# Giving each image of a pair its own reciprocal-deviation buffer in the fused convolution and linear-attention kernel

A Trainium2 kernel in raw Bass, reviewed for correctness before it was run.

## The reference

~~~python
import numpy as np
import jax
import jax.numpy as jnp
def _softmax(x, axis=-1):
    return jax.nn.softmax(x, axis=axis)
def _gelu(x):
    return jax.nn.gelu(x, approximate=True)
def _silu(x):
    return jax.nn.silu(x)
def _sigmoid(x):
    return jax.nn.sigmoid(x)
def _layernorm(x, axis=-1, eps=1e-05):
    m = jnp.mean(x, axis=axis, keepdims=True)
    v = jnp.var(x, axis=axis, keepdims=True)
    return (x - m) / jnp.sqrt(v + eps)
def _scatter_add(tgt, idx, src, axis=0):
    return tgt.at[idx].add(src)
def _segment_sum(src, seg, n):
    return jax.ops.segment_sum(src, seg, n)
kernel_name = 'mk_conv_seq_d2_conv_nchw128_r2_b4e403'
def setup_inputs(seed: int=0):
    np.random.seed(seed)
    _w = jnp.asarray
    def _rec_inputs():
        import jax
        import jax.numpy as jnp
        _gk = jax.random.key(seed)
        x = -0.000125 + 0.9999 * jax.random.normal(jax.random.fold_in(_gk, 1), (16, 64, 64, 64), jnp.float32)
        return x
    x = _rec_inputs()
    def _L0_conv_setup():
        import jax, jax.numpy as jnp
        import numpy as np
        from jax import lax
        H_STEP = 1.0 / 3.0
        N_STEPS = 3
        def _conv(x, w):
            return lax.conv_general_dilated(x, w, window_strides=(1, 1), padding='SAME', dimension_numbers=('NCHW', 'OIHW', 'NCHW'))
        key = jax.random.key(seed)
        ks = jax.random.split(key, 5)
        B, C, H, W = (16, 64, 64, 64)
        fan_in = C * 9
        return {'x': jax.random.normal(ks[0], (B, C, H, W), dtype=jnp.float32), 'w1': jax.random.normal(ks[1], (C, C, 3, 3), dtype=jnp.float32) * (2.0 / fan_in) ** 0.5, 'b1': jax.random.normal(ks[2], (C,), dtype=jnp.float32) * 0.01, 'w2': jax.random.normal(ks[3], (C, C, 3, 3), dtype=jnp.float32) * (2.0 / fan_in) ** 0.5, 'b2': jax.random.normal(ks[4], (C,), dtype=jnp.float32) * 0.01}
    _L0_conv_all = _L0_conv_setup()
    _L0_conv_in = {k: v for k, v in _L0_conv_all.items() if k in ('w1', 'b1', 'w2', 'b2')}
    del _L0_conv_all
    def _L1_conv_setup():
        import jax, jax.numpy as jnp
        import numpy as np
        MIDC = 64
        HEADS = 8
        HEADC = MIDC // HEADS
        EPS = 1e-05
        def _ln(t, w, b):
            m = t.mean(-1, keepdims=True)
            s = jnp.std(t, axis=-1, ddof=1, keepdims=True)
            return w * ((t - m) / (s + EPS)) + b
        key = jax.random.key(seed)
        ks = jax.random.split(key, 8)
        B, C, H, W = (8, MIDC, 128, 128)
        s = 1.0 / np.sqrt(C)
        x = jax.random.normal(ks[0], (B, C, H, W), dtype=jnp.float32)
        qkv_w = jax.random.normal(ks[1], (3 * C, C), dtype=jnp.float32) * s
        o1_w = jax.random.normal(ks[2], (C, C), dtype=jnp.float32) * s
        o2_w = jax.random.normal(ks[3], (C, C), dtype=jnp.float32) * s
        kln_w = 1.0 + 0.1 * jax.random.normal(ks[4], (HEADS, 1, HEADC), dtype=jnp.float32)
        kln_b = 0.1 * jax.random.normal(ks[5], (HEADS, 1, HEADC), dtype=jnp.float32)
        vln_w = 1.0 + 0.1 * jax.random.normal(ks[6], (HEADS, 1, HEADC), dtype=jnp.float32)
        vln_b = 0.1 * jax.random.normal(ks[7], (HEADS, 1, HEADC), dtype=jnp.float32)
        return {'x': x, 'qkv_w': qkv_w, 'o1_w': o1_w, 'o2_w': o2_w, 'kln_w': kln_w, 'kln_b': kln_b, 'vln_w': vln_w, 'vln_b': vln_b}
    _L1_conv_all = _L1_conv_setup()
    _L1_conv_in = {k: v for k, v in _L1_conv_all.items() if k in ('qkv_w', 'o1_w', 'o2_w', 'kln_w', 'kln_b', 'vln_w', 'vln_b')}
    del _L1_conv_all
    return {'x': x, 'L0_conv_w1': _L0_conv_in['w1'], 'L0_conv_b1': _L0_conv_in['b1'], 'L0_conv_w2': _L0_conv_in['w2'], 'L0_conv_b2': _L0_conv_in['b2'], 'L1_conv_qkv_w': _L1_conv_in['qkv_w'], 'L1_conv_o1_w': _L1_conv_in['o1_w'], 'L1_conv_o2_w': _L1_conv_in['o2_w'], 'L1_conv_kln_w': _L1_conv_in['kln_w'], 'L1_conv_kln_b': _L1_conv_in['kln_b'], 'L1_conv_vln_w': _L1_conv_in['vln_w'], 'L1_conv_vln_b': _L1_conv_in['vln_b']}
def reference(x, L0_conv_w1, L0_conv_b1, L0_conv_w2, L0_conv_b2, L1_conv_qkv_w, L1_conv_o1_w, L1_conv_o2_w, L1_conv_kln_w, L1_conv_kln_b, L1_conv_vln_w, L1_conv_vln_b):
    import jax
    import jax.numpy as jnp
    def _L0_conv_ref(x, w1, b1, w2, b2):
        import jax, jax.numpy as jnp
        import numpy as np
        from jax import lax
        H_STEP = 1.0 / 3.0
        N_STEPS = 3
        def _conv(x, w):
            return lax.conv_general_dilated(x, w, window_strides=(1, 1), padding='SAME', dimension_numbers=('NCHW', 'OIHW', 'NCHW'))
        for _ in range(N_STEPS):
            t = jax.nn.relu(_conv(x, w1) + b1[None, :, None, None])
            x = x + H_STEP * (_conv(t, w2) + b2[None, :, None, None])
        return jax.nn.relu(x)
    def _L1_conv_ref(x, qkv_w, o1_w, o2_w, kln_w, kln_b, vln_w, vln_b):
        import jax, jax.numpy as jnp
        import numpy as np
        MIDC = 64
        HEADS = 8
        HEADC = MIDC // HEADS
        EPS = 1e-05
        def _ln(t, w, b):
            m = t.mean(-1, keepdims=True)
            s = jnp.std(t, axis=-1, ddof=1, keepdims=True)
            return w * ((t - m) / (s + EPS)) + b
        B, C, H, W = x.shape
        hc = C // HEADS
        N = H * W
        qkv = jnp.einsum('oc,bchw->bhwo', qkv_w, x)
        qkv = qkv.reshape(B, N, HEADS, 3 * hc).transpose(0, 2, 1, 3)
        q, k, v = jnp.split(qkv, 3, axis=-1)
        k = _ln(k, kln_w, kln_b)
        v = _ln(v, vln_w, vln_b)
        kv = jnp.einsum('bhnd,bhne->bhde', k, v) / N
        o = jnp.einsum('bhnd,bhde->bhne', q, kv)
        o = o.transpose(0, 2, 1, 3).reshape(B, H, W, C).transpose(0, 3, 1, 2)
        ret = o + x
        u = jnp.einsum('oc,bchw->bohw', o1_w, ret)
        u = jax.nn.gelu(u, approximate=False)
        u = jnp.einsum('oc,bchw->bohw', o2_w, u) + x
        return jax.nn.gelu(u, approximate=False)
    def _gn(v, G=32, eps=1e-05):
        B_, C_, H_, W_ = v.shape
        g = v.reshape(B_, G, C_ // G, H_, W_)
        m = jnp.mean(g, axis=(2, 3, 4), keepdims=True)
        s = jnp.var(g, axis=(2, 3, 4), keepdims=True)
        return ((g - m) / jnp.sqrt(s + eps)).reshape(v.shape)
    def _ln_c(v, eps=1e-06):
        m = jnp.mean(v, axis=1, keepdims=True)
        s = jnp.var(v, axis=1, keepdims=True)
        return (v - m) / jnp.sqrt(s + eps)
    def _ln_t(v, eps=1e-05):
        m = jnp.mean(v, axis=-1, keepdims=True)
        s = jnp.var(v, axis=-1, keepdims=True)
        return (v - m) / jnp.sqrt(s + eps)
    def _to_tokens(v):
        B_, C_, H_, W_ = v.shape
        return v.reshape(B_, C_, H_ * W_).transpose(0, 2, 1)
    def _from_tokens(t, like):
        B_, C_, H_, W_ = like.shape
        return t.transpose(0, 2, 1).reshape(B_, C_, H_, W_)
    x = _L0_conv_ref(x, L0_conv_w1, L0_conv_b1, L0_conv_w2, L0_conv_b2)
    x = _L1_conv_ref(x, L1_conv_qkv_w, L1_conv_o1_w, L1_conv_o2_w, L1_conv_kln_w, L1_conv_kln_b, L1_conv_vln_w, L1_conv_vln_b)
    return x
_drawn_inputs = setup_inputs
def setup_inputs(seed=0):
    import zlib
    import numpy as np
    out = dict(_drawn_inputs(seed))
    spreads = {}
    factors = {'L0_conv_b1': 8.0, 'L0_conv_b2': 8.0}
    for name, (base, spread) in spreads.items():
        noise = np.random.default_rng([zlib.crc32(name.encode()), seed]).standard_normal(out[name].shape)
        drawn = base * np.exp(spread * noise) if base else spread * noise
        out[name] = jnp.asarray(drawn.astype(out[name].dtype))
    for name, factor in factors.items():
        out[name] = (out[name] * factor).astype(out[name].dtype)
    return out
~~~

## The kernel before

This version failed with a data race:

~~~text
RaceCondition: Single-core race (core 0)
READ(rstd) without proper synchronization with prior op WRITE(rstd) which is Activation instruction #1162, but this READ is only synchronized with Activation instructions through #1161.
Prior Instruction I-1432 : ACT Activation wait:S[squares_summed]>=124 out=[dt.float32@rstd_set:[[512, 128], [1, 256]]] in=[dt.float32@variance_set:[[512, 128], [1, 256]], 0, 0.14285714285714285, 0] func=ActivationFunctionType.Sqrt  update:S[std_ready]++1
Current Instruction I-3033 : DVE TensorTensor wait:S[rstd_ready]>=29 out=[dt.float32@kv_set+1040:[[4160, 128], [65, 8], [1, 64]]] in=[dt.float32@kv_set+1040:[[4160, 128], [65, 8], [1, 64]], dt.float32@rstd_set+128:[[512, 128], [1, 64], [0, 8]]] op=AluOpType.mult  update:S[normalised]++1
~~~

~~~python
import concourse.bass as bass
from concourse import mybir
from contextlib import ExitStack
F32 = mybir.dt.float32
F32R = mybir.dt.float32r
ALU = mybir.AluOpType
ACT = mybir.ActivationFunctionType
AX = mybir.AxisListType
IMAGES, CH, ROWS, COLS = 16, 64, 64, 64
P = 2 * CH
PAIRS = IMAGES // 2
GROUPS = ROWS // 2
SKEWED = GROUPS + 1
PIX = GROUPS * COLS
STEPS = 3
H_STEP = 1.0 / 3.0
K = 3
PADDED = COLS + 2
BANK = 512
HEADS, HD = 8, 8
KV = 2 * CH
LN_EPS = 1e-5
ONE = CH + 1
BLOCKS = PIX // P
PER_BANK = BANK // (2 * KV)
PROJ = BLOCKS // PER_BANK
PX_BANK = 2 * PER_BANK
TAILS = PIX // BANK
SIZES = ((7, 7, 7, 6, 6), (8, 8, 8, 8))
SLOTS = [(k, k % 2, (k // 2) % 2, k // 4) for k in range(4 * STEPS)]
CHUNKS = [(slot, img, conv, step, sum(SIZES[conv][:n]), size)
          for slot, img, conv, step in SLOTS for n, size in enumerate(SIZES[conv])]
NC = len(CHUNKS)
SLOT_END = [sum(c[0] <= slot for c in CHUNKS) for slot in range(len(SLOTS))]
CONV_BANKS = 3
RING = 4
assert NC % CONV_BANKS == 0
X_SPLIT = {46: (0, 0), 47: (0, 1), 48: (1, 0), 49: (1, 1)}
PROJECT, DEVIATION, INVERT, NORMALISE, OUTER, FOLD, UP, DOWN = (
    "project", "deviation", "invert", "normalise", "outer", "fold", "up", "down")
def steps(kind, img, *numbers):
    return [(kind, img, k) for k in numbers]
EARLY = {50: steps(PROJECT, 0, 0, 1, 2),
         51: steps(PROJECT, 0, 3, 4, 5) + steps(DEVIATION, 0, 0),
         52: steps(PROJECT, 0, 6, 7) + steps(DEVIATION, 0, 1) + steps(INVERT, 0, 0),
         53: steps(INVERT, 0, 1)}
LATE = {n: [] for n in range(NC)}
for _k in range(PROJ):
    LATE[_k // 2] += steps(NORMALISE, 0, _k)
    LATE[_k // 2 + 1] += steps(OUTER, 0, _k)
    LATE[_k + 5] += steps(PROJECT, 1, _k)
for _half in range(2):
    LATE[9 + 4 * _half] += steps(DEVIATION, 1, _half)
    LATE[10 + 4 * _half] += steps(INVERT, 1, _half)
for _k in range(PROJ):
    _gap = 12 + _k // 2 + _k // 4
    LATE[_gap] += steps(NORMALISE, 1, _k)
    LATE[_gap + 1] += steps(OUTER, 1, _k)
for _k in range(4):
    LATE[5 + _k] += steps(FOLD, 0, _k)
    LATE[18 + _k] += steps(FOLD, 1, _k)
for _img, _at in ((0, 17), (1, 22)):
    for _c in range(TAILS):
        LATE[_at + _c] += steps(UP, _img, _c)
    for _c in range(TAILS):
        LATE[_at + 1 + _c] += steps(DOWN, _img, _c)
EARLY_LAST = {50: steps(PROJECT, 0, 0, 1, 2, 3),
              51: steps(PROJECT, 0, 4, 5, 6, 7) + steps(DEVIATION, 0, 0, 1),
              52: steps(INVERT, 0, 0) + steps(PROJECT, 1, 0, 1),
              53: steps(INVERT, 0, 1) + steps(NORMALISE, 0, 0, 1) + steps(PROJECT, 1, 2, 3)}
LAST = (steps(PROJECT, 1, 4, 5) + steps(NORMALISE, 0, 2, 3) + steps(OUTER, 0, 0, 1, 2, 3) + steps(DEVIATION, 1, 0)
        + steps(PROJECT, 1, 6, 7) + steps(NORMALISE, 0, 4, 5, 6, 7) + steps(OUTER, 0, 4, 5, 6, 7)
        + steps(DEVIATION, 1, 1) + steps(INVERT, 1, 0) + steps(FOLD, 0, 0) + steps(NORMALISE, 1, 0)
        + steps(FOLD, 0, 1) + steps(NORMALISE, 1, 1) + steps(FOLD, 0, 2) + steps(INVERT, 1, 1) + steps(FOLD, 0, 3)
        + steps(NORMALISE, 1, 2) + steps(UP, 0, 0) + steps(NORMALISE, 1, 3, 4) + steps(UP, 0, 1)
        + steps(NORMALISE, 1, 5) + steps(DOWN, 0, 0) + steps(NORMALISE, 1, 6) + steps(UP, 0, 2)
        + steps(NORMALISE, 1, 7) + steps(DOWN, 0, 1) + steps(OUTER, 1, *range(PROJ)) + steps(FOLD, 1, 0)
        + steps(UP, 0, 3) + steps(FOLD, 1, 1) + steps(DOWN, 0, 2) + steps(FOLD, 1, 2) + steps(DOWN, 0, 3)
        + steps(FOLD, 1, 3) + steps(UP, 1, 0, 1) + steps(DOWN, 1, 0) + steps(UP, 1, 2) + steps(DOWN, 1, 1)
        + steps(UP, 1, 3) + steps(DOWN, 1, 2, 3))
def ring_uses(early, late):
    return [s for part in (early, late) for s in sum(part.values(), []) if s[0] in (PROJECT, UP, DOWN)]
RING_USES = ring_uses(EARLY, LATE)
RING_LAST = ring_uses(EARLY_LAST, {0: LAST})
assert sorted(RING_USES) == sorted(RING_LAST)
assert len(RING_USES) % RING == 0
def i_is(i, value):
    return isinstance(i, int) and i == value
def conv_attention_kernel(nc, x, w1, b1, w2, b2, qkv_w, o1_w, o2_w, kln_w, kln_b, vln_w, vln_b, out):
    x_v = x.rearrange("(i k) c (j p) w -> i k p c j w", k=2, p=2)
    out_v = out.rearrange("(i k) c (j p) w -> i k p c j w", k=2, p=2)
    ctx = ExitStack()
    with ctx:
        def sb(name, shape, dt=F32):
            return ctx.enter_context(nc.sbuf_tensor(name, shape, dt))
        def sem(name):
            return ctx.enter_context(nc.semaphore(name))
        def pair_of(name, shape, dt=F32):
            return [sb(f"{name}{k}", shape, dt) for k in range(2)]
        x_in_both = sb("x_in", [P, BLOCKS * 2 * 2 * ONE])
        x_in = [x_in_both[:, PIX * k:PIX * (k + 1)].rearrange("p (j w) -> p j w", w=COLS) for k in range(2)]
        x_res = pair_of("x_res", [P, GROUPS, COLS])
        x_hi = pair_of("x_hi", [P, GROUPS, PADDED], F32R)
        x_lo = pair_of("x_lo", [P, GROUPS, PADDED], F32R)
        t_hi = pair_of("t_hi", [P, SKEWED, PADDED], F32R)
        t_lo = pair_of("t_lo", [P, SKEWED, PADDED], F32R)
        drain = [sb(f"drain{k}", [P, BANK]) for k in range(CONV_BANKS)]
        f = pair_of("f", [P, PIX])
        f_hi = pair_of("f_hi", [P, PIX], F32R)
        f_lo = pair_of("f_lo", [P, PIX], F32R)
        kv = sb("kv", [P, BLOCKS * 2 * 2, ONE])
        kv_last = x_in_both[:, :].rearrange("p (g c) -> p g c", c=ONE)
        squares = pair_of("squares", [P, BANK])
        variance = sb("variance", [P, PROJ, BANK // HD])
        rstd = sb("rstd", [P, PROJ, BANK // HD])
        g = pair_of("g", [P, BANK])
        g_hi = pair_of("g_hi", [P, BANK], F32R)
        g_lo = pair_of("g_lo", [P, BANK], F32R)
        y = [sb(f"y{k}", [P, BANK]) for k in range(4)]
        w_hi = sb("w_hi", [P, 2 * 2 * K, P], F32R)
        w_lo = sb("w_lo", [P, 2 * 2 * K, P], F32R)
        kvw_hi = sb("kvw_hi", [P, 2 * KV], F32R)
        kvw_lo = sb("kvw_lo", [P, 2 * KV], F32R)
        gw_hi = pair_of("gw_hi", [P, P], F32R)
        gw_lo = pair_of("gw_lo", [P, P], F32R)
        o2_hi = sb("o2_hi", [P, P], F32R)
        o2_lo = sb("o2_lo", [P, P], F32R)
        b1_col = sb("b1_col", [P, 1])
        b2_col = sb("b2_col", [P, 1])
        b2_third = sb("b2_third", [P, 1])
        ident = sb("ident", [P, P])
        ident2 = sb("ident2", [CH, 2, CH])
        head_mask = sb("head_mask", [CH, HEADS, HD])
        k_affine = sb("k_affine", [ONE, CH])
        v_affine = sb("v_affine", [ONE, CH])
        ln_cols = sb("ln_cols", [CH, 2])
        q_w = sb("q_w", [ONE, CH])
        o1_t = sb("o1_t", [CH, CH])
        outer_sb = sb("outer_sb", [ONE, ONE])
        half_affine = sb("half_affine", [ONE, CH])
        kv_head = sb("kv_head", [ONE, CH])
        mix = sb("mix", [CH, 2, CH])
        w_raw = [f[k][0:CH, 0:CH * K * K] for k in range(2)]
        w_taps = [f[k][0:CH, 1024:1024 + K * (K + 2) * CH].rearrange("o (x s c) -> o x s c", x=K, s=K + 2)
                  for k in range(2)]
        kv_rows = squares[0][:, 0:CH]
        kv_rows2 = squares[0][:, 0:2 * CH].rearrange("o (r c) -> o r c", r=2)
        o_rows = squares[1][0:CH, 0:2 * CH].rearrange("o (r c) -> o r c", r=2)
        o1_rows = squares[1][0:CH, 2 * CH:3 * CH]
        kvw_sum = g[0][:, 0:KV // HD]
        kvw_mean = g[0][:, 64:64 + KV // HD]
        kvw_centred = g[1][:, 0:KV]
        banks = [ctx.enter_context(nc.psum_tensor(f"bank{k}", [P, BANK], F32)) for k in range(8)]
        conv_ps = banks[0:CONV_BANKS]
        ring_ps = banks[CONV_BANKS:CONV_BANKS + RING]
        small_ps = banks[7]
        outer_ps = small_ps[0:ONE, 0:ONE]
        half_ps = small_ps[0:ONE, 128:128 + CH]
        head_ps = small_ps[0:CH, 192:192 + CH]
        mix_ps = small_ps[0:CH, 256:256 + CH]
        gw_ps = small_ps[:, 320:320 + CH]
        w_in = [sem(f"w_in{k}") for k in range(2)]
        biases_in = sem("biases_in")
        rest_in = sem("rest_in")
        zeroed = sem("zeroed")
        ident_made = sem("ident_made")
        consts_made = sem("consts_made")
        taps_ready = sem("taps_ready")
        transposed = sem("transposed")
        w_hi_written = sem("w_hi_written")
        setup_step = sem("setup_step")
        weights_split = sem("weights_split")
        conv_ready = sem("conv_ready")
        drained = sem("drained")
        edge_cleared = sem("edge_cleared")
        residual_added = sem("residual_added")
        final_relu = sem("final_relu")
        hi_written = sem("hi_written")
        conv_out = sem("conv_out")
        x_loaded = [[sem(f"x_loaded{k}_{half}") for half in range(2)] for k in range(2)]
        x_hi_split = sem("x_hi_split")
        x_split = sem("x_split")
        proj_ready = sem("proj_ready")
        proj_taken = sem("proj_taken")
        squares_summed = sem("squares_summed")
        std_ready = sem("std_ready")
        std_eps = sem("std_eps")
        rstd_ready = sem("rstd_ready")
        normalised = sem("normalised")
        small_ready = sem("small_ready")
        gw_hi_written = sem("gw_hi_written")
        small_taken = sem("small_taken")
        up_ready = sem("up_ready")
        gelu_done = sem("gelu_done")
        g_split = sem("g_split")
        down_ready = sem("down_ready")
        down_added = sem("down_added")
        y_ready = sem("y_ready")
        stored = [sem(f"stored{k}") for k in range(4)]
        def w_ps(xx):
            return ring_ps[xx][:, 0:2 * P].rearrange("p (s o) -> p s o", s=2)
        block = ctx.enter_context(nc.Block())
        REST_DMAS = 3 + 3 + 4
        TAPS_AT, TRANSPOSE_AT, SPLIT_AT = {0: 1, 5: 2}, {1: 1, 6: 2}, {2: 1, 8: 2}
        @block.sync
        def _(sp):
            def load_half(i, k, half):
                groups = slice(16 * half, 16 * half + 16)
                for p in range(2):
                    sp.dma_start(x_in[k][CH * p:CH * p + CH, groups, :], x_v[i, k, p][:, groups, :]
                                 ).then_inc(x_loaded[k][half], 16)
            for half in range(2):
                load_half(0, 0, half)
            for p in range(2):
                sp.dma_start(b1_col[CH * p:CH * p + CH, :], b1.rearrange("(c a) -> c a", a=1)).then_inc(biases_in, 16)
                sp.dma_start(b2_col[CH * p:CH * p + CH, :], b2.rearrange("(c a) -> c a", a=1)).then_inc(biases_in, 16)
            for half in range(2):
                load_half(0, 1, half)
            sp.dma_start(w_raw[1], w2.rearrange("o c y x -> o (c y x)")).then_inc(w_in[1], 16)
            qkv_v = qkv_w.rearrange("(h t d) c -> t h d c", h=HEADS, t=3)
            for t, rows in enumerate((q_w[0:CH, :], kv_rows[0:CH, :], kv_rows[CH:P, :])):
                sp.dma_start(rows, qkv_v[t]).then_inc(rest_in, 16)
            sp.dma_start(o1_rows, o1_w).then_inc(rest_in, 16)
            for r in range(2):
                sp.dma_start(o_rows[:, r, :], o2_w).then_inc(rest_in, 16)
            for k, (w, b, mat) in enumerate(((kln_w, kln_b, k_affine), (vln_w, vln_b, v_affine))):
                sp.dma_start(ln_cols[:, k:k + 1], w.rearrange("h a d -> (h d) a")).then_inc(rest_in, 16)
                sp.dma_start(mat[CH:ONE, :], b.rearrange("h a d -> a (h d)")).then_inc(rest_in, 16)
            for k in range(4):
                sp.sem_inc(stored[k], 32)
            def load(i, k):
                sp.wait_ge(conv_out, i * NC + SLOT_END[2 + k])
                for half in range(2):
                    load_half(i + 1, k, half)
            def store(a, k, c):
                sp.wait_ge(y_ready, a * 2 * TAILS + k * TAILS + c + 1)
                for p in range(2):
                    sp.dma_start(out_v[a, k, p][:, c * 8:c * 8 + 8, :],
                                 y[c][CH * p:CH * p + CH, :].rearrange("c (j w) -> c j w", w=COLS)
                                 ).then_inc(stored[c], 16)
            def iteration(i, loads, stores):
                if loads:
                    load(i, 0)
                    load(i, 1)
                if stores:
                    for k in range(2):
                        for c in range(TAILS):
                            store(i - 1, k, c)
            iteration(0, True, False)
            with sp.Fori(1, PAIRS - 1) as i:
                iteration(i, True, True)
            iteration(PAIRS - 1, False, True)
            iteration(PAIRS, False, True)
            for k in range(4):
                sp.wait_ge(stored[k], 32 * (1 + IMAGES))
        @block.gpsimd
        def _(pool):
            nc.gpsimd.memset(ident[:, :], 0.0).then_inc(zeroed, 1)
            pool.wait_ge(zeroed, 1)
            nc.gpsimd.affine_select(out=ident[:, :], in_=ident[:, :], compare_op=ALU.not_equal, fill=1.0,
                                    base=0, pattern=[[-1, P]], channel_multiplier=1).then_inc(ident_made, 1)
            for k in range(2):
                for t in (t_hi, t_lo):
                    nc.gpsimd.memset(t[k][:, :, 0:PADDED:PADDED - 1].bitcast(F32), 0.0).then_inc(consts_made, 1)
            nc.gpsimd.memset(kv[:, :, CH:ONE], 1.0).then_inc(consts_made, 1)
            nc.gpsimd.memset(head_mask[:, :, :], 1.0 / (ROWS * COLS)).then_inc(zeroed, 1)
            pool.wait_ge(zeroed, 2)
            nc.gpsimd.affine_select(out=head_mask[:, :, :], in_=head_mask[:, :, :], compare_op=ALU.is_ge, fill=0.0,
                                    base=0, pattern=[[-HD, HEADS], [0, HD]], channel_multiplier=1).then_inc(zeroed, 1)
            pool.wait_ge(zeroed, 3)
            nc.gpsimd.affine_select(out=head_mask[:, :, :], in_=head_mask[:, :, :], compare_op=ALU.is_ge, fill=0.0,
                                    base=HD - 1, pattern=[[HD, HEADS], [0, HD]], channel_multiplier=-1
                                    ).then_inc(consts_made, 1)
        @block.scalar
        def _(act):
            act.dma_start(w_raw[0], w1.rearrange("o c y x -> o (c y x)")).then_inc(w_in[0], 16)
            def split_x_hi(i, k, half):
                groups = slice(16 * half, 16 * half + 16)
                act.wait_ge(x_loaded[k][half], 32 * (i + 1))
                nc.scalar.activation(x_hi[k][:, groups, 1:COLS + 1], x_in[k][:, groups, :], ACT.Copy
                                     ).then_inc(x_hi_split, 1)
            def split_w_hi(k):
                act.wait_ge(transposed, k + 1)
                for xx in range(K):
                    at = k * 2 * K + xx
                    nc.scalar.activation(w_hi[:, at:at + K + 1:K, :], w_ps(xx), ACT.Copy).then_inc(w_hi_written, 1)
            split_w_hi(0)
            for half in range(2):
                split_x_hi(0, 0, half)
            act.wait_ge(biases_in, 16 * 4)
            def set_up(n):
                if n == 0:
                    for half in range(2):
                        split_x_hi(0, 1, half)
                if SPLIT_AT.get(n) == 1:
                    split_w_hi(1)
            def drain_conv(i, n):
                slot, img, conv, step, g0, size = CHUNKS[n]
                act.wait_ge(conv_ready, i * NC + n + 1)
                if not (i_is(i, 0) and n < CONV_BANKS):
                    act.wait_ge(conv_out, i * NC + n - CONV_BANKS + 1)
                to, at = drain[n % CONV_BANKS][:, 0:size * COLS], conv_ps[n % CONV_BANKS][:, 0:size * COLS]
                if conv == 0:
                    nc.scalar.activation(to, at, ACT.Relu, bias=b1_col[:, :])
                    nc.scalar.activation(t_hi[img][:, g0:g0 + size, 1:COLS + 1],
                                         at.rearrange("p (j w) -> p j w", w=COLS), ACT.Relu, bias=b1_col[:, :]
                                         ).then_inc(drained, 1)
                else:
                    nc.scalar.activation(to, at, ACT.Identity, bias=b2_third[:, :], scale=H_STEP).then_inc(drained, 1)
            def attention(a, todo, uses):
                for s in todo:
                    kind, img, k = s
                    rows = kv_last if img and uses is RING_LAST else kv
                    if kind == PROJECT:
                        done = a * 2 * PROJ + img * PROJ + k
                        act.wait_ge(proj_ready, done + 1)
                        if img and k == 0 and uses is RING_USES:
                            act.wait_ge(small_ready, a * 10 + 1)
                        ps = ring_ps[uses.index(s) % RING]
                        nc.scalar.activation(rows[:, 2 * PX_BANK * k:2 * PX_BANK * (k + 1), 0:CH],
                                             ps[:, :].rearrange("p (g c) -> p g c", c=CH), ACT.Copy)
                        if img or k >= 2:
                            act.wait_ge(squares_summed, done - 1)
                        nc.scalar.activation(squares[k % 2][:, :], ps[:, :], ACT.Square).then_inc(proj_taken, 1)
                    elif kind == DEVIATION:
                        act.wait_ge(squares_summed, a * 2 * PROJ + img * PROJ + (k + 1) * PROJ // 2)
                        half = slice(k * PROJ // 2, (k + 1) * PROJ // 2)
                        nc.scalar.activation(rstd[:, half, :], variance[:, half, :], ACT.Sqrt,
                                             scale=1.0 / (HD - 1)).then_inc(std_ready, 1)
                    elif kind == UP:
                        done = a * 2 * TAILS + img * TAILS + k
                        act.wait_ge(up_ready, done + 1)
                        if img or k >= 2:
                            act.wait_ge(g_split, done - 1)
                            act.wait_ge(down_ready, done - 1)
                        ps = ring_ps[uses.index(s) % RING]
                        nc.scalar.activation(g[k % 2][:, :], ps[:, :], ACT.Gelu)
                        nc.scalar.activation(g_hi[k % 2][:, :], ps[:, :], ACT.Gelu).then_inc(gelu_done, 1)
                    elif kind == DOWN:
                        act.wait_ge(down_added, a * 2 * TAILS + img * TAILS + k + 1)
                        nc.scalar.activation(y[k][:, :], y[k][:, :], ACT.Gelu).then_inc(y_ready, 1)
            def iteration(i, attends, splits, first=False):
                for n in range(NC):
                    drain_conv(i, n)
                    if first:
                        set_up(n)
                    if attends:
                        attention(i - 1, LATE[n], RING_USES)
                    attention(i, EARLY.get(n, []) if splits else EARLY_LAST.get(n, []),
                              RING_USES if splits else RING_LAST)
                    if splits and n in X_SPLIT:
                        split_x_hi(i + 1, *X_SPLIT[n])
            iteration(0, attends=False, splits=True, first=True)
            with act.Fori(1, PAIRS - 1) as i:
                iteration(i, attends=True, splits=True)
            iteration(PAIRS - 1, attends=True, splits=False)
            attention(PAIRS - 1, LAST, RING_LAST)
        @block.vector
        def _(dve):
            v = nc.vector
            steps = 0
            def link(instruction):
                nonlocal steps
                steps += 1
                instruction.then_inc(setup_step, 1)
                dve.wait_ge(setup_step, steps)
            def taps(k):
                v.memset(w_taps[k][:, :, 0, :], 0.0)
                v.memset(w_taps[k][:, :, K + 1, :], 0.0)
                dve.wait_ge(w_in[k], 16)
                raw = w_raw[k].rearrange("o (c y x) -> o y x c", y=K, x=K)
                for r in range(K):
                    last = v.tensor_copy(w_taps[k][:, :, 1 + r, :], raw[:, r if k == 0 else K - 1 - r, :, :])
                return last
            def split_w_lo(k):
                for xx in range(K):
                    at = k * 2 * K + xx
                    dve.wait_ge(w_hi_written, k * K + xx + 1)
                    last = v.tensor_tensor(w_lo[:, at:at + K + 1:K, :], w_ps(xx),
                                           w_hi[:, at:at + K + 1:K, :].bitcast(F32), ALU.subtract)
                return last
            def split_x_lo(i, k, half):
                groups = slice(16 * half, 16 * half + 16)
                dve.wait_ge(x_hi_split, i * 4 + 2 * k + half + 1)
                v.tensor_tensor(x_lo[k][:, groups, 1:COLS + 1], x_in[k][:, groups, :],
                                x_hi[k][:, groups, 1:COLS + 1].bitcast(F32), ALU.subtract).then_inc(x_split, 1)
            def split_small(hi, lo, value):
                link(v.tensor_copy(hi, value))
                return v.tensor_tensor(lo, value, hi.bitcast(F32), ALU.subtract)
            def set_up(n):
                if n == 0:
                    for half in range(2):
                        split_x_lo(0, 1, half)
                if TAPS_AT.get(n) == 1:
                    dve.wait_ge(biases_in, 16 * 4)
                    link(v.tensor_scalar(b2_third[:, :], b2_col[:, :], H_STEP, None, ALU.mult))
                    taps(1).then_inc(taps_ready, 1)
                if SPLIT_AT.get(n) == 1:
                    split_w_lo(1).then_inc(weights_split, 1)
                if TAPS_AT.get(n) == 2:
                    for w in (kvw_hi, kvw_lo, *gw_hi, *gw_lo, o2_hi, o2_lo):
                        v.memset(w[:, :].bitcast(F32), 0.0)
                    v.memset(kv_head[CH:ONE, :], 0.0)
                    v.memset(q_w[CH:ONE, :], 0.0)
                    dve.wait_ge(rest_in, 16 * REST_DMAS)
                    v.tensor_copy(kv_rows2[:, 1, :], kv_rows2[:, 0, :])
                    v.tensor_copy(ident2[:, 0, :], ident[0:CH, 0:CH])
                    v.tensor_copy(ident2[:, 1, :], ident[0:CH, 0:CH])
                    v.tensor_scalar(k_affine[0:CH, :], ident[0:CH, 0:CH], ln_cols[:, 0:1], None, ALU.mult)
                    v.tensor_scalar(v_affine[0:CH, :], ident[0:CH, 0:CH], ln_cols[:, 1:2], None, ALU.mult
                                    ).then_inc(taps_ready, 1)
                if SPLIT_AT.get(n) == 2:
                    dve.wait_ge(transposed, 3)
                    heads = banks[7][:, 0:KV].rearrange("p (h d) -> p h d", d=HD)
                    link(v.tensor_reduce(kvw_sum, heads, AX.X, ALU.add))
                    link(v.tensor_scalar(kvw_mean, kvw_sum, 1.0 / HD, None, ALU.mult))
                    link(v.tensor_tensor(kvw_centred.rearrange("p (h d) -> p h d", d=HD), heads,
                                         kvw_mean.rearrange("p (h a) -> p h a", a=1).broadcast_to([P, KV // HD, HD]),
                                         ALU.subtract))
                    for p in range(2):
                        rows = slice(CH * p, CH * p + CH)
                        split_small(kvw_hi[rows, KV * p:KV * p + KV], kvw_lo[rows, KV * p:KV * p + KV],
                                    kvw_centred[rows, :])
                        split_small(o2_hi[rows, CH * p:CH * p + CH], o2_lo[rows, CH * p:CH * p + CH],
                                    banks[7][rows, KV:KV + CH])
                    v.tensor_copy(o1_t[:, :], banks[7][0:CH, KV + CH:KV + 2 * CH]).then_inc(weights_split, 1)
            dve.wait_ge(ident_made, 1)
            taps(0).then_inc(taps_ready, 1)
            for k in range(2):
                for t in (x_hi, x_lo):
                    v.memset(t[k][:, :, 0:PADDED:PADDED - 1].bitcast(F32), 0.0)
            split_w_lo(0).then_inc(weights_split, 1)
            for half in range(2):
                split_x_lo(0, 0, half)
            dve.wait_ge(consts_made, 6)
            def take_conv(i, n):
                slot, img, conv, step, g0, size = CHUNKS[n]
                dve.wait_ge(drained, i * NC + n + 1)
                value = drain[n % CONV_BANKS][:, 0:size * COLS].rearrange("p (j w) -> p j w", w=COLS)
                if conv == 0:
                    hi, lo = (t[img][:, g0:g0 + size, 1:COLS + 1] for t in (t_hi, t_lo))
                    before = 2 * sum(c[2] == 0 for c in SLOTS[:slot])
                    edges = 2 * sum(c[2] == 0 for c in SLOTS)
                    if g0 == 0:
                        v.memset(value[CH:P, 0, :], 0.0)
                        v.memset(hi[CH:P, 0, :].bitcast(F32), 0.0).then_inc(edge_cleared, 1)
                        dve.wait_ge(edge_cleared, i * edges + before + 1)
                    if g0 + size == SKEWED:
                        v.memset(value[0:CH, size - 1, :], 0.0)
                        v.memset(hi[0:CH, size - 1, :].bitcast(F32), 0.0).then_inc(edge_cleared, 1)
                        dve.wait_ge(edge_cleared, i * edges + before + 2)
                else:
                    before = sum(c[2] for c in CHUNKS[:n])
                    groups = slice(g0, g0 + size)
                    pixels = slice(g0 * COLS, (g0 + size) * COLS)
                    source = (x_in if step == 0 else x_res)[img][:, groups, :]
                    total = x_res[img][:, groups, :] if step < STEPS - 1 else value
                    v.tensor_tensor(total, value, source, ALU.add).then_inc(residual_added, 1)
                    dve.wait_ge(residual_added, i * sum(c[2] for c in CHUNKS) + before + 1)
                    value = total
                    if step == STEPS - 1:
                        value = f[img][:, pixels]
                        v.tensor_scalar(value, drain[n % CONV_BANKS][:, :], 0.0, None, ALU.max).then_inc(final_relu, 1)
                        dve.wait_ge(final_relu, i * 2 * TAILS + img * TAILS + g0 // size + 1)
                        hi, lo = f_hi[img][:, pixels], f_lo[img][:, pixels]
                    else:
                        hi, lo = (t[img][:, groups, 1:COLS + 1] for t in (x_hi, x_lo))
                    v.tensor_copy(hi, value).then_inc(hi_written, 1)
                    dve.wait_ge(hi_written, i * sum(c[2] for c in CHUNKS) + before + 1)
                v.tensor_tensor(lo, value, hi.bitcast(F32), ALU.subtract).then_inc(conv_out, 1)
            def attention(a, todo, uses):
                for s in todo:
                    kind, img, k = s
                    rows = kv_last if img and uses is RING_LAST else kv
                    bank = a * 2 * PROJ + img * PROJ + k
                    tail = a * 2 * TAILS + img * TAILS + k
                    if kind == PROJECT:
                        dve.wait_ge(proj_taken, bank + 1)
                        v.tensor_reduce(variance[:, k, :], squares[k % 2][:, :].rearrange("p (h d) -> p h d", d=HD),
                                        AX.X, ALU.add).then_inc(squares_summed, 1)
                    elif kind == INVERT:
                        half = rstd[:, k * PROJ // 2:(k + 1) * PROJ // 2, :]
                        dve.wait_ge(std_ready, a * 4 + img * 2 + k + 1)
                        v.tensor_scalar(half, half, LN_EPS, None, ALU.add).then_inc(std_eps, 1)
                        dve.wait_ge(std_eps, a * 4 + img * 2 + k + 1)
                        v.reciprocal(half, half).then_inc(rstd_ready, 1)
                    elif kind == NORMALISE:
                        dve.wait_ge(rstd_ready, a * 4 + img * 2 + k // (PROJ // 2) + 1)
                        rows = rows[:, 2 * PX_BANK * k:2 * PX_BANK * (k + 1), 0:CH].rearrange("p g (h d) -> p g h d", d=HD)
                        scale = rstd[:, k, :].rearrange("p (g h a) -> p g h a", h=HEADS, a=1)
                        v.tensor_tensor(rows, rows, scale.broadcast_to([P, 2 * PX_BANK, HEADS, HD]), ALU.mult
                                        ).then_inc(normalised, 1)
                    elif kind == OUTER and k == PROJ - 1:
                        dve.wait_ge(small_ready, a * 10 + img * 5 + 1)
                        v.tensor_copy(outer_sb[:, :], outer_ps).then_inc(small_taken, 1)
                    elif kind == FOLD:
                        dve.wait_ge(small_ready, a * 10 + img * 5 + k + 2)
                        if k == 0:
                            v.tensor_copy(half_affine[:, :], half_ps).then_inc(small_taken, 1)
                        elif k == 1:
                            v.tensor_tensor(kv_head[0:CH, :], head_ps, head_mask[:, :, :].rearrange("p h d -> p (h d)"),
                                            ALU.mult).then_inc(small_taken, 1)
                        elif k == 2:
                            v.tensor_tensor(mix[:, 0, :], mix_ps, ident2[:, 0, :], ALU.add)
                            v.tensor_tensor(mix[:, 1, :], mix_ps, ident2[:, 1, :], ALU.add).then_inc(small_taken, 1)
                        else:
                            for p in range(2):
                                rows = cols = slice(CH * p, CH * p + CH)
                                v.tensor_copy(gw_hi[img][rows, cols], gw_ps[rows, :]).then_inc(gw_hi_written, 1)
                                dve.wait_ge(gw_hi_written, a * 4 + img * 2 + p + 1)
                                low = v.tensor_tensor(gw_lo[img][rows, cols], gw_ps[rows, :],
                                                      gw_hi[img][rows, cols].bitcast(F32), ALU.subtract)
                            low.then_inc(small_taken, 1)
                    elif kind == UP:
                        dve.wait_ge(gelu_done, tail + 1)
                        v.tensor_tensor(g_lo[k % 2][:, :], g[k % 2][:, :], g_hi[k % 2][:, :].bitcast(F32),
                                        ALU.subtract).then_inc(g_split, 1)
                    elif kind == DOWN:
                        dve.wait_ge(down_ready, tail + 1)
                        dve.wait_ge(stored[k], 32 * (a * 2 + img + 1))
                        v.tensor_tensor(y[k][:, :], ring_ps[uses.index(s) % RING][:, :], f[img][:, BANK * k:BANK * (k + 1)],
                                        ALU.add).then_inc(down_added, 1)
            def iteration(i, attends, splits, first=False):
                for n in range(NC):
                    take_conv(i, n)
                    if not splits and n == SLOT_END[3]:
                        v.memset(kv_last[:, :, CH:ONE], 1.0)
                    if first:
                        set_up(n)
                    if attends:
                        attention(i - 1, LATE[n], RING_USES)
                    attention(i, EARLY.get(n, []) if splits else EARLY_LAST.get(n, []),
                              RING_USES if splits else RING_LAST)
                    if splits and n in X_SPLIT:
                        split_x_lo(i + 1, *X_SPLIT[n])
            iteration(0, attends=False, splits=True, first=True)
            with dve.Fori(1, PAIRS - 1) as i:
                iteration(i, attends=True, splits=True)
            iteration(PAIRS - 1, attends=True, splits=False)
            attention(PAIRS - 1, LAST, RING_LAST)
        @block.tensor
        def _(pe):
            mm = nc.tensor.matmul
            def transpose_taps(k):
                pe.wait_ge(taps_ready, k + 1)
                for xx in range(K):
                    for q in range(4):
                        last = nc.tensor.transpose(w_ps(xx)[:, q // 2, CH * (q % 2):CH * (q % 2 + 1)],
                                                   w_taps[k][:, xx, q:q + 2, :].rearrange("o s c -> o (s c)"),
                                                   ident[0:CH, 0:CH])
                last.then_inc(transposed, 1)
            def transpose_rest():
                pe.wait_ge(taps_ready, 3)
                nc.tensor.transpose(banks[7][:, 0:KV], kv_rows2.rearrange("o r c -> o (r c)"), ident[:, :])
                nc.tensor.transpose(banks[7][:, KV:KV + CH], o_rows.rearrange("o r c -> o (r c)"), ident[0:CH, 0:CH])
                nc.tensor.transpose(banks[7][0:CH, KV + CH:KV + 2 * CH], o1_rows, ident[0:CH, 0:CH]
                                    ).then_inc(transposed, 1)
            def set_up(n):
                if TRANSPOSE_AT.get(n) == 1:
                    transpose_taps(1)
                if TRANSPOSE_AT.get(n) == 2:
                    transpose_rest()
            transpose_taps(0)
            pe.wait_ge(weights_split, 1)
            def three(ps, lhs, rhs, first, last):
                mm(ps, lhs[0], rhs[0], start=first, stop=False)
                mm(ps, lhs[0], rhs[1], start=False, stop=False)
                return mm(ps, lhs[1], rhs[0], start=False, stop=last)
            def convolve(i, n):
                slot, img, conv, step, g0, size = CHUNKS[n]
                if slot < 2:
                    pe.wait_ge(x_split, i * 4 + 2 * slot + 1 + (g0 + size >= GROUPS // 2))
                elif g0 == 0:
                    if i_is(i, 0) and slot == 2:
                        pe.wait_ge(weights_split, 2)
                    pe.wait_ge(conv_out, i * NC + SLOT_END[slot - 2])
                if not (i_is(i, 0) and n < CONV_BANKS):
                    pe.wait_ge(drained, i * NC + n - CONV_BANKS + 1)
                hi, lo, pad = (x_hi, x_lo, 1) if conv == 0 else (t_hi, t_lo, 0)
                top, bottom = conv == 0 and g0 == 0, conv == 0 and g0 + size == SKEWED
                for nth, stack in enumerate((1, 0) if top else (0, 1)):
                    skip_first, skip_last = int(top and stack == 0), int(bottom and stack == 1)
                    ps = conv_ps[n % CONV_BANKS][:, skip_first * COLS:(size - skip_last) * COLS]
                    groups = slice(g0 + stack - pad + skip_first, g0 + stack - pad + size - skip_last)
                    for xx in range(K):
                        at = (conv * 2 + (stack if conv == 0 else 1 - stack)) * K + xx
                        cols = slice(xx, xx + COLS)
                        last = three(ps, (w_hi[:, at, :], w_lo[:, at, :]),
                                     (hi[img][:, groups, cols], lo[img][:, groups, cols]),
                                     nth == 0 and xx == 0, nth == 1 and xx == K - 1)
                last.then_inc(conv_ready, 1)
            def ring_free(a, s, uses):
                r = uses.index(s)
                if r >= RING:
                    kind, img, k = uses[r - RING]
                    if kind == PROJECT:
                        pe.wait_ge(proj_taken, a * 2 * PROJ + img * PROJ + k + 1)
                    elif kind == UP:
                        pe.wait_ge(gelu_done, a * 2 * TAILS + img * TAILS + k + 1)
                    else:
                        pe.wait_ge(down_added, a * 2 * TAILS + img * TAILS + k + 1)
                return ring_ps[r % RING]
            def attention(a, todo, uses):
                for s in todo:
                    kind, img, k = s
                    rows = kv_last if img and uses is RING_LAST else kv
                    tail = a * 2 * TAILS + img * TAILS + k
                    if kind == PROJECT:
                        pe.wait_ge(conv_out, a * NC + SLOT_END[9 + img] + k // 2 + 1)
                        if i_is(a, 0) and k == 0:
                            pe.wait_ge(weights_split, 3)
                        ps = ring_free(a, s, uses)
                        for j in range(PER_BANK):
                            at = slice(P * (PER_BANK * k + j), P * (PER_BANK * k + j + 1))
                            to = ps[:, 2 * KV * j:2 * KV * (j + 1)]
                            mm(to, f_hi[img][:, at], kvw_hi[:, :], start=True, stop=False)
                            mm(to, f_hi[img][:, at], kvw_lo[:, :], start=False, stop=False)
                            last = mm(to, f_lo[img][:, at], kvw_hi[:, :], start=False, stop=True)
                        last.then_inc(proj_ready, 1)
                    elif kind == OUTER:
                        pe.wait_ge(normalised, a * 2 * PROJ + img * PROJ + k + 1)
                        if img and k == 0:
                            pe.wait_ge(small_taken, a * 10 + 5)
                        for j in range(PX_BANK):
                            at = 2 * (PX_BANK * k + j)
                            last = mm(outer_ps, rows[:, at, :], rows[:, at + 1, :], start=(k == 0 and j == 0),
                                      stop=(k == PROJ - 1 and j == PX_BANK - 1))
                        if k == PROJ - 1:
                            last.then_inc(small_ready, 1)
                    elif kind == FOLD:
                        pe.wait_ge(small_taken, a * 10 + img * 5 + k + 1)
                        if k == 0:
                            last = mm(half_ps, outer_sb[:, :], k_affine[:, :], start=True, stop=True)
                        elif k == 1:
                            last = mm(head_ps, half_affine[:, :], v_affine[:, :], start=True, stop=True)
                        elif k == 2:
                            last = mm(mix_ps, kv_head[:, :], q_w[:, :], start=True, stop=True)
                        else:
                            last = mm(gw_ps, mix[:, :, :].rearrange("p r c -> p (r c)"), o1_t[:, :],
                                      start=True, stop=True)
                        last.then_inc(small_ready, 1)
                    elif kind == UP:
                        if k == 0:
                            pe.wait_ge(small_taken, a * 10 + img * 5 + 5)
                        at = slice(BANK * k, BANK * (k + 1))
                        three(ring_free(a, s, uses)[:, :], (gw_hi[img][:, :], gw_lo[img][:, :]), (f_hi[img][:, at], f_lo[img][:, at]),
                              True, True).then_inc(up_ready, 1)
                    elif kind == DOWN:
                        pe.wait_ge(g_split, tail + 1)
                        three(ring_free(a, s, uses)[:, :], (o2_hi[:, :], o2_lo[:, :]), (g_hi[k % 2][:, :], g_lo[k % 2][:, :]),
                              True, True).then_inc(down_ready, 1)
            def iteration(i, attends, splits, first=False):
                for n in range(NC):
                    convolve(i, n)
                    if first:
                        set_up(n)
                    if attends:
                        attention(i - 1, LATE[n], RING_USES)
                    attention(i, EARLY.get(n, []) if splits else EARLY_LAST.get(n, []),
                              RING_USES if splits else RING_LAST)
            iteration(0, attends=False, splits=True, first=True)
            with pe.Fori(1, PAIRS - 1) as i:
                iteration(i, attends=True, splits=True)
            iteration(PAIRS - 1, attends=True, splits=False)
            attention(PAIRS - 1, LAST, RING_LAST)
_INS = ["x", "L0_conv_w1", "L0_conv_b1", "L0_conv_w2", "L0_conv_b2", "L1_conv_qkv_w", "L1_conv_o1_w", "L1_conv_o2_w",
        "L1_conv_kln_w", "L1_conv_kln_b", "L1_conv_vln_w", "L1_conv_vln_b"]
def kernel(**inputs):
    import numpy as np
    import concourse.bacc as bacc
    from concourse.bass_utils import run_bass_kernel_spmd
    nc = bacc.Bacc("TRN2", target_bir_lowering=False, num_devices=1, dynamic_dma_scratch_size=1024)
    arrays, args = {}, []
    for name in _INS:
        a = np.ascontiguousarray(inputs[name])
        arrays[f"in_{name}"] = a
        args.append(nc.dram_tensor(f"in_{name}", a.shape, mybir.dt.from_np(a.dtype), kind="ExternalInput").ap())
    args.append(nc.dram_tensor("out", (IMAGES, CH, ROWS, COLS), F32, kind="ExternalOutput").ap())
    conv_attention_kernel(nc, *args)
    r = run_bass_kernel_spmd(nc, [arrays], core_ids=[0])
    return r.results[0]["out"]
~~~

## The change

The kernel runs three residual convolution steps and a linear-attention block on eight pairs of images, with hand-placed semaphores and a separate tail schedule for the last pair. In that tail the deviation of image 1 is computed while image 0 is still being normalised. The change makes `rstd` a pair indexed by image, so the scalar engine writes one buffer while the vector engine reads the other. Semaphores, schedules and arithmetic stay as they were.

~~~diff
--- before.py
+++ after.py
@@ -111,9 +111,9 @@
         kv = sb("kv", [P, BLOCKS * 2 * 2, ONE])
         kv_last = x_in_both[:, :].rearrange("p (g c) -> p g c", c=ONE)
         squares = pair_of("squares", [P, BANK])
         variance = sb("variance", [P, PROJ, BANK // HD])
-        rstd = sb("rstd", [P, PROJ, BANK // HD])
+        rstd = pair_of("rstd", [P, PROJ, BANK // HD])
         g = pair_of("g", [P, BANK])
         g_hi = pair_of("g_hi", [P, BANK], F32R)
         g_lo = pair_of("g_lo", [P, BANK], F32R)
         y = [sb(f"y{k}", [P, BANK]) for k in range(4)]
@@ -324,9 +324,9 @@
                         nc.scalar.activation(squares[k % 2][:, :], ps[:, :], ACT.Square).then_inc(proj_taken, 1)
                     elif kind == DEVIATION:
                         act.wait_ge(squares_summed, a * 2 * PROJ + img * PROJ + (k + 1) * PROJ // 2)
                         half = slice(k * PROJ // 2, (k + 1) * PROJ // 2)
-                        nc.scalar.activation(rstd[:, half, :], variance[:, half, :], ACT.Sqrt,
+                        nc.scalar.activation(rstd[img][:, half, :], variance[:, half, :], ACT.Sqrt,
                                              scale=1.0 / (HD - 1)).then_inc(std_ready, 1)
                     elif kind == UP:
                         done = a * 2 * TAILS + img * TAILS + k
                         act.wait_ge(up_ready, done + 1)
@@ -478,17 +478,17 @@
                         dve.wait_ge(proj_taken, bank + 1)
                         v.tensor_reduce(variance[:, k, :], squares[k % 2][:, :].rearrange("p (h d) -> p h d", d=HD),
                                         AX.X, ALU.add).then_inc(squares_summed, 1)
                     elif kind == INVERT:
-                        half = rstd[:, k * PROJ // 2:(k + 1) * PROJ // 2, :]
+                        half = rstd[img][:, k * PROJ // 2:(k + 1) * PROJ // 2, :]
                         dve.wait_ge(std_ready, a * 4 + img * 2 + k + 1)
                         v.tensor_scalar(half, half, LN_EPS, None, ALU.add).then_inc(std_eps, 1)
                         dve.wait_ge(std_eps, a * 4 + img * 2 + k + 1)
                         v.reciprocal(half, half).then_inc(rstd_ready, 1)
                     elif kind == NORMALISE:
                         dve.wait_ge(rstd_ready, a * 4 + img * 2 + k // (PROJ // 2) + 1)
                         rows = rows[:, 2 * PX_BANK * k:2 * PX_BANK * (k + 1), 0:CH].rearrange("p g (h d) -> p g h d", d=HD)
-                        scale = rstd[:, k, :].rearrange("p (g h a) -> p g h a", h=HEADS, a=1)
+                        scale = rstd[img][:, k, :].rearrange("p (g h a) -> p g h a", h=HEADS, a=1)
                         v.tensor_tensor(rows, rows, scale.broadcast_to([P, 2 * PX_BANK, HEADS, HD]), ALU.mult
                                         ).then_inc(normalised, 1)
                     elif kind == OUTER and k == PROJ - 1:
                         dve.wait_ge(small_ready, a * 10 + img * 5 + 1)
~~~

## The check

The check is the build for the chip, then a run in the instruction-level simulator with its race detector on. The run must end, and the outputs must be finite and agree with the reference within bounds. The ways it can end:

A. it passes
B. a data race: two accesses to the same memory (SBUF, PSUM or DRAM) that nothing orders, a PSUM bank conflict among them
C. a semaphore race: a wait that different increments can meet, or an increment or clear that is not ordered with a wait and can change what the wait sees
D. deadlock or hang: instructions wait on each other for ever, whether the build finds the cycle, the simulator stops, or the run times out
E. NaN or inf turns up in an output or on the way
F. wrong values: finite, but they differ from the reference by more than the check allows
G. a read of memory that was never written or still holds another tile's data, or an access out of bounds
H. the build refuses the kernel: no space, an operand or instruction that the hardware rules do not allow, or a check of the builder such as low-precision accumulation
I. the chip stops the program with an error

## The review, before the run

**The reported race.** DVE waited for `rstd_ready>=29`, which is a=7, image 0, half 0. It read offset 128, so this is NORMALISE 0 2 in `LAST`. The ACT write waited for `squares_summed>=124`, which is 112+8+4, so it is DEVIATION 1 0. Nothing made DVE's read wait for that write, or the reverse. Now the write goes to `rstd[1]` and the read to `rstd[0]`. All three users (DEVIATION, INVERT, NORMALISE) index by `img`, and no other use of `rstd` remains.

**Reuse of `rstd[img]` across pairs.** DEVIATION of pair a+1 waits for `squares_summed` of that pair. DVE makes those increments after its NORMALISE reads of pair a, in program order. Safe.

**`variance` is still shared.** In `EARLY_LAST`, INVERT 0 0 waits for `std_ready` before PROJECT 1 0,1 overwrites slots 0 and 1. INVERT 0 1 precedes PROJECT 1 2,3, and slots 4 to 7 come later. DEVIATION 1 0 reads slots 0..3 while DVE writes 4..7, which are disjoint. Safe.

The old run stopped early in `LAST`, so the rest of that list deserves the least trust.

**Ring banks.** `RING_LAST` has 32 uses. PROJECT takes 0..15, then UP 0 0=16, UP 0 1=17, DOWN 0 0=18, UP 0 2=19, DOWN 0 1=20, UP 0 3=21, DOWN 0 2=22, DOWN 0 3=23. Image 1 follows at 24..31. Each use waits for the reader of use r-4. For example, 20 waits for `gelu_done` 8a+1, 24 for `down_added` 8a+2, and 31 for `gelu_done` 8a+7. Every awaited event precedes its waiter in every engine's list, so no cycle appears.

**Bank 7.** OUTER 1 0 waits for `small_taken` 10a+5, after the last read of `gw_ps`. Each FOLD waits for the previous take. `small_ready` and `small_taken` both make ten increments per pair. OUTER 0 0 of the last pair is ordered after FOLD 1 3 of pair 6 through `normalised`. `outer_sb`, `half_affine`, `kv_head` and `mix` are rewritten only after `small_ready` has shown their reads done.

**`kv` and `kv_last`.** Image 1 of the last pair uses the `x_in` storage. Its final readers are the slot 2 and 3 residual adds, before the ones `memset` at `n == SLOT_END[3]`. ACT fills columns 0..63 of all 64 groups and DVE fills column 64, so nothing is read unwritten.

**`g`, `g_hi`, `g_lo`, `y`.** Except at k=0 and 1 of image 0, UP waits for `g_split` and `down_ready` at done-1, which covers the use two back. DVE's `stored[k]` wait for a=7, image 0 is 480 = 32 + 14·32. Image 1 needs 512, which SP supplies after `y_ready`. Safe.

**`squares`.** The Square waits for `squares_summed >= done - 1`, the reduction two banks back. Safe.

**SBUF space.** The declared tensors sum to 223,288 bytes per partition before and 225,336 after. Rounding each tensor up to 32 bytes adds about 230. The Trainium skill page on SBUF gives 224 KiB active, 229,376 bytes. With `dynamic_dma_scratch_size=1024` taken off, 228,352 remain. It fits with under 3 KiB spare, provided no other reservation exists.

**Values.** No output comparison has been shown yet.
- The tap layout works for both convolutions. In the skewed `t`, partition half 0 holds row 2g and half 1 holds row 2g-1. Slots 0 and 4 are the zero taps, and the reversed order for `w2` matches.
- The weights are centred over each head and the variance is scaled by 1/7. Epsilon is added to the deviation, as in the reference.
- The masked product carries 1/4096, and `mix` plus identity gives `o + x`.
- `rstd[img][:, k, :]` splits into 8 groups by 8 heads, matching the rows.
- The three-term hi/lo products keep error small.

The remaining doubts are an unseen order in the tail, the SBUF margin and the comparison bounds.

A 86%, B 5%, C 1%, D 1%, E 1%, F 3%, G 1%, H 2%, I 0%
Forecast: A.

## The result

The version passed the check.

## Why

**What the first version settles.** Its report places the fault. DVE waited for `rstd_ready>=29`, which is 7·4+1, and read `kv_set+1040`, which is group 16. That is `NORMALISE` of image 0, k=2, in the last pair. ACT's Sqrt waited for `squares_summed>=124`, which is 112+8+4, so it was `DEVIATION` 1 0. The 124th increment is the reduction for `PROJECT` 1 3. DVE issues that reduction before `NORMALISE` 0 2, so ACT could overwrite slots 0 to 3 while image 0 still needed slots 2 and 3.

**Why one buffer was enough in the loop.** In `LATE`, image 0 is normalised in gaps 0 to 3. `DEVIATION` 1 0 stands in gap 9, behind the reductions of gaps 5 to 8. DVE's own order therefore put every old read before the increments ACT waited for. In the last pair's schedule, `EARLY_LAST` and then `LAST`, image 1 is reduced before image 0 is fully normalised. The buffer's second half had the same overlap, because `DEVIATION` 1 1 needs 128 and DVE reaches that before `NORMALISE` 0 4. That second overlap was not run on its own.

**Why the pair closes it.** Write, inversion and read now all use `rstd[img]`. Within one image, `act.wait_ge(squares_summed, ...)`, `std_ready`, `std_eps` and `rstd_ready` form a chain. Across pairs, `DEVIATION` of the next pair waits for reductions that DVE issues after its last `NORMALISE` of the same image. The counts stay at four per pair in the order 0 0, 0 1, 1 0, 1 1, so no wait value had to move. Had only the write been given the index and the other steps been left on `rstd[0]`, `INVERT` 1 0 would have worked on image 0's buffer and `rstd[1]` would have been written but never read. That slip was not run.

**`variance` stays single.** Slots 0 to 3 are rewritten by `PROJECT` 1 0..3, after `INVERT` 0 0 has waited for `std_ready`. Slots 4 to 7 are rewritten after `INVERT` 0 1. In the last schedule ACT also makes the `proj_taken` increments for these reductions after both of image 0's `DEVIATION` steps, so the order holds by that route too.

**The rest of `LAST`.** The earlier run never got far into it. The pass now covers it:
- Ring use r waits for the reader of use r−4. Uses 0 to 3 have no such wait. They are held by `pe.wait_ge(conv_out, ...)`, whose increments DVE makes, behind ACT's drain, after both engines' ring reads of the previous pair.
- `kv_last` lies in `x_in` storage, whose last readers are the residual adds of slots 2 and 3. The ones `memset` comes at `n == SLOT_END[3]`, which is 18, after both slots.
- Bank 7 is passed back and forth by `small_ready` and `small_taken`, ten each per pair.

**Space and values.** The declared tensors grow by 2,048 bytes to 225,336 per partition, and the build took them. The output comparison passed.

**Not settled.** The size of the error against the bounds and the SBUF left over are not printed. No run isolates the second half's race.

## On a chip

The Trainium skill's page "ScalarE: Activation LUTs" calls the Sqrt budget loose, and here Sqrt feeds every reciprocal deviation. How the chip rounds the hi/lo split into F32R tensors is not shown here. No chip run is shown.

## The review in hindsight

The forecast was right. The deciding step was to decode 29 and 124 into pair, image and half. It then saw that write and read land in different buffers, and that the reuse in the next pair is ordered by "DVE makes those increments after its NORMALISE reads of pair a, in program order". Checking the still-shared `variance` and naming the unreached rest of `LAST` put the effort where a second fault could have hidden.

There is some real looseness. "The Square waits for `squares_summed >= done - 1`" is stated without its condition, `if img or k >= 2`. For image 0, k=0 and 1, the order comes instead through `proj_ready` and `conv_out`, behind DVE's earlier reductions. Likewise, ring uses 0 to 3 have no r−4 wait, yet the review says each use has one. Both places are safe, but the reasons given do not cover them. The review also leaves out that `DEVIATION` 1 1 had the same overlap as the reported one.

## What to carry to other kernels

A buffer that is safe in the steady loop can race in a separately written last trip, where the same steps stand in another order. For each special schedule, list the writer's wait value and check whether the last reader comes before or after the increment that meets it. When a buffer is doubled, check that producer, in-place steps and consumer all take the same index, and then check the neighbours that stayed single.
